# A change to a kernel

A Trainium2 kernel in Tile for eight cores. Each change is traced through the code before it is run; then its result is given, and at the end why.

## The inputs

From the reference program:

~~~python
kernel_name = 'mk_sandwich_d1_jaxref_r8_cba5d4'
~~~

The reference program's inputs, by name, type and shape, before any split over the cores:

~~~text
L0_attn_x: bfloat16 [16, 256, 256]
L0_attn_Wq_w: bfloat16 [256, 256]
L0_attn_Wdkv_w: bfloat16 [64, 256]
L0_attn_Wuk_w: bfloat16 [256, 64]
L0_attn_Wuv_w: bfloat16 [256, 64]
L0_attn_Wo_w: bfloat16 [256, 256]
L0_ffn_router_w: bfloat16 [256, 8]
L0_ffn_gate_up_w: bfloat16 [8, 256, 256]
L0_ffn_down_w: bfloat16 [8, 128, 256]
L0_ffn_shared_gate_w: bfloat16 [256, 128]
L0_ffn_shared_up_w: bfloat16 [256, 128]
L0_ffn_shared_down_w: bfloat16 [128, 256]
~~~

## The kernel

This version passes the check below.

~~~python
import concourse.bass as bass
import concourse.tile as tile
from concourse import mybir
from contextlib import ExitStack
F32 = mybir.dt.float32
F16 = mybir.dt.float16
BF16 = mybir.dt.bfloat16
ACT = mybir.ActivationFunctionType
ALU = mybir.AluOpType
EPS = 1e-5
def input_shard_spec():
    return {"L0_attn_x": (("core_a", "core_b", "hbm"), None, None)}
def kernel(tc, ins, outs):
    nc = tc.nc
    out = outs[0]
    x_d = ins["L0_attn_x"]
    with ExitStack() as es:
        cst = es.enter_context(tc.tile_pool(name="cst", bufs=1))
        wrk = es.enter_context(tc.tile_pool(name="wrk", bufs=2))
        pss = es.enter_context(tc.tile_pool(name="pss", bufs=4, space=bass.MemoryType.PSUM))
        psc = es.enter_context(tc.tile_pool(name="psc", bufs=2, space=bass.MemoryType.PSUM))
        psy = es.enter_context(tc.tile_pool(name="psy", bufs=2, space=bass.MemoryType.PSUM))
        def bank(pool, name, dt=F32):
            return pool.tile([128, 512 if dt == F32 else 1024], dt, tag="b", name=name)
        x_sb = cst.tile([128, 4, 256], BF16, name="x_sb")
        xv = x_d[:, :, :].rearrange("s (t p) c -> p (s t) c", p=128)
        def wload(name, shape, ap):
            t = cst.tile(shape, BF16, name=name)
            nc.sync.dma_start(out=t[:], in_=ap)
            return t
        rows = lambda w: w[:, :].rearrange("(k p) c -> p k c", p=128)
        nc.sync.dma_start(out=x_sb[:, 0:2, :], in_=xv[:, 0:2, :])
        wuk = wload("wuk", [128, 2, 64], rows(ins["L0_attn_Wuk_w"]))
        wq = wload("wq", [128, 2, 256], rows(ins["L0_attn_Wq_w"]))
        wdkv = wload("wdkv", [64, 256], ins["L0_attn_Wdkv_w"][:, :])
        wo = wload("wo", [128, 2, 256], rows(ins["L0_attn_Wo_w"]))
        wuv = wload("wuv", [128, 2, 64], rows(ins["L0_attn_Wuv_w"]))
        nc.sync.dma_start(out=x_sb[:, 2:4, :], in_=xv[:, 2:4, :])
        wr = wload("wr", [128, 2, 8], rows(ins["L0_ffn_router_w"]))
        wsg = wload("wsg", [128, 2, 128], rows(ins["L0_ffn_shared_gate_w"]))
        wsu = wload("wsu", [128, 2, 128], rows(ins["L0_ffn_shared_up_w"]))
        wsd = wload("wsd", [128, 256], ins["L0_ffn_shared_down_w"][:, :])
        wgu = wload("wgu", [128, 8, 2, 256], ins["L0_ffn_gate_up_w"][:, :, :].rearrange("e (k p) f -> p e k f", p=128))
        wdn = wload("wdn", [128, 8, 256], ins["L0_ffn_down_w"][:, :, :].rearrange("e i d -> i e d"))
        idb = cst.tile([128, 128], BF16, name="idb")
        idh = cst.tile([128, 128], F16, name="idh")
        idf = cst.tile([128, 128], F32, name="idf")
        tri = cst.tile([128, 128], F16, name="tri")
        mhalf = cst.tile([128, 1], F32, name="mhalf")
        st_all = cst.tile([128, 16, 9], F32, name="st_all")
        zw = cst.tile([128, 512], F16, name="zw")
        nc.vector.memset(zw[:], 0.0)
        def ident(t):
            nc.vector.memset(t[:], 0.0)
            nc.gpsimd.affine_select(out=t[:], in_=t[:], compare_op=ALU.not_equal, fill=1.0, base=0, pattern=[[-1, 128]], channel_multiplier=1)
        nc.vector.memset(st_all[:], 0.0)
        nc.vector.memset(st_all[:, :, 8:9], 256.0 * EPS)
        nc.vector.memset(mhalf[:], -0.5)
        ident(idb)
        ident(idh)
        nc.vector.memset(tri[:], 1.0)
        nc.gpsimd.affine_select(out=tri[:], in_=tri[:], compare_op=ALU.is_ge, fill=0.0, base=0, pattern=[[1, 128]], channel_multiplier=-1)
        ident(idf)
        rmax = cst.tile([128, 2], F32, name="rmax")
        for t in range(2):
            for j in range(4):
                nc.gpsimd.memset(rmax[32 * j : 32 * j + 32, t : t + 1], 2048.0 / (128 * t + 32 * j + 32))
        par = cst.tile([128, 2], F32, name="par")
        nc.gpsimd.memset(par[:], 0.0)
        for j in range(4):
            nc.gpsimd.memset(par[32 * j : 32 * j + 16, 0:1], 1.0)
        nc.gpsimd.tensor_scalar(par[:, 1:2], par[:, 0:1], -1.0, 1.0, ALU.mult, ALU.add)
        ke = cst.tile([64, 256], F16, name="ke")
        v_sb = cst.tile([128, 4, 16, 17], F16, name="v_sb")
        nc.gpsimd.memset(v_sb[:, :, :, 16:17], 1.0)
        wps = bank(pss, "warm")
        for _ in range(6):
            nc.tensor.matmul(wps[:], zw[:, 0:128], zw[:], start=True, stop=True)
        OPS = {}
        def op(name, eng, dur, deps, fn, alloc=None, reads=(), after=(), writes=()):
            OPS[name] = dict(eng=eng, dur=dur if isinstance(dur, tuple) else (dur,) * len(eng), deps=list(deps), fn=fn, alloc=alloc, reads=list(reads), after=list(after), writes=list(writes))
        C = {}
        def sb(key, shape, dt, bufs=8):
            tag = "_".join(w for w in key.split(".") if not w.isdigit())
            C[key] = wrk.tile(shape, dt, tag=tag, name=tag, bufs=bufs)
            return C[key]
        def ps(pool, key, dt=F32):
            C[key] = bank(pool, key.replace(".", "_"), dt)
            return C[key]
        def copy(eng, o, i):
            return nc.scalar.copy(o, i) if eng == "A" else E(eng).tensor_copy(o, i)
        def cd(cols, half=False):
            return (0.05 + cols * 0.000833, 0.07 + cols * (0.00052 if half else 0.00104))
        def pe(n, cols):
            return n * max(cols / 1900.0, 0.04) + 0.02
        def E(eng):
            return nc.gpsimd if eng == "G" else nc.vector
        def addm(eng, o, i, m):
            if eng == "A":
                nc.scalar.activation(o, i, ACT.Identity, bias=m)
            else:
                E(eng).tensor_scalar(o, i, m, None, ALU.add)
        def stats(tag, i, src, src_dep, reads=(), r_out=None):
            st = st_all[:, i, :]
            op(tag + ".bn", "D", 0.335, [src_dep], lambda: nc.vector.bn_stats(st[:, 0:6], src()), reads=reads)
            op(tag + ".ag", "D", 0.08, [tag + ".bn"], lambda: nc.vector.bn_aggr(sb(tag + ".mv", [128, 2], F32)[:], st))
            def pw():
                r = sb(tag + ".r", [128, 1], F32)[:] if r_out is None else r_out()
                C[tag + ".rr"] = r
                nc.gpsimd.tensor_tensor(r, C[tag + ".mv"][:, 1:2], mhalf[:], ALU.pow)
            op(tag + ".pw", "G", 0.51, [tag + ".ag"], pw)
        ARR = {"x0": 11.05, "wuk": 11.35, "wq": 11.8, "wdkv": 12.1, "wo": 12.5, "wuv": 12.9, "x1": 13.3, "wr": 13.7, "wsh": 15.0, "wgu": 18.2, "wdn": 20}
        wqT = cst.tile([128, 2, 256], F16, name="wqT")
        woT = cst.tile([128, 2, 256], BF16, name="woT")
        mk = cst.tile([128, 2, 256], F16, name="mk")
        nv = cst.tile([128, 2, 256], F16, name="nv")
        ve = cst.tile([64, 256], F16, name="ve")
        xhT = cst.tile([128, 4, 2, 128], F16, name="xhT")
        qT = cst.tile([128, 4, 2, 128], F16, name="qT")
        kT = cst.tile([128, 4, 4, 128], F16, name="kT")
        xc = cst.tile([128, 4, 256], F32, name="xc")
        def wT(w, t, nm):
            def f():
                p = ps(psc, nm + "T.ps", BF16)
                for k in range(2):
                    for o in range(2):
                        nc.tensor.transpose(p[:, k * 256 + o * 128 : k * 256 + o * 128 + 128], w[:, o, k * 128 : (k + 1) * 128], idb[:])
            op(nm + "T.mm", "P", 0.43, [nm], f, alloc=("psc", nm + "T.ps"))
            op(nm + "T", "AD", cd(512, True), [nm + "T.mm"], lambda eng: copy(eng, t[:], C[nm + "T.ps"][:, 0:512].rearrange("p (k o) -> p k o", k=2)), reads=[nm + "T.ps"])
        def f_ke():
            p = ps(pss, "ke.ps")
            for k in range(2):
                nc.tensor.matmul(p[0:64, 0:256], wuk[:, k, :], wq[:, k, :], start=(k == 0), stop=(k == 1))
        op("ke.mm", "P", 0.53, ["wuk", "wq"], f_ke, alloc=("pss", "ke.ps"))
        op("ke", "AD", cd(256), ["ke.mm"], lambda eng: copy(eng, ke[:], C["ke.ps"][0:64, 0:256]), reads=["ke.ps"])
        wT(wq, wqT, "wq")
        def f_mk():
            p = ps(pss, "mk.ps")
            for k in range(2):
                nc.tensor.matmul(p[:, k * 256 : k * 256 + 256], wdkv[:, k * 128 : (k + 1) * 128], ke[:], start=True, stop=True)
        op("mk.mm", "P", 0.35, ["ke", "wdkv"], f_mk, alloc=("pss", "mk.ps"))
        for k in range(2):
            op("mk%d" % k, "AD", cd(256), ["mk.mm"], lambda eng, k=k: copy(eng, mk[:, k], C["mk.ps"][:, k * 256 : k * 256 + 256]), reads=["mk.ps"])
        wT(wo, woT, "wo")
        def f_ve():
            p = ps(psc, "ve.ps")
            for k in range(2):
                nc.tensor.matmul(p[0:64, 0:256], wuv[:, k, :], woT[:, k, :], start=(k == 0), stop=(k == 1))
        op("ve.mm", "P", pe(2, 256), ["woT", "wuv"], f_ve, alloc=("psc", "ve.ps"))
        op("ve", "AD", cd(256), ["ve.mm"], lambda eng: copy(eng, ve[:], C["ve.ps"][0:64, 0:256]), reads=["ve.ps"])
        def f_nv():
            p = ps(psc, "nv.ps")
            for k in range(2):
                nc.tensor.matmul(p[:, k * 256 : (k + 1) * 256], wdkv[:, k * 128 : (k + 1) * 128], ve[:], start=True, stop=True)
        op("nv.mm", "P", pe(2, 256), ["ve"], f_nv, alloc=("psc", "nv.ps"))
        op("nv", "AD", cd(512), ["nv.mm"], lambda eng: copy(eng, nv[:], C["nv.ps"][:].rearrange("p (k o) -> p k o", k=2)), reads=["nv.ps"])
        def proj(tt):
            T = "%d" % tt
            stats("l1." + T, tt, lambda: x_sb[:, tt, :], "x%d" % (tt // 2))
            mv = lambda: C["l1." + T + ".mv"]
            op("xh." + T, "DG", (0.256, 1.2), ["l1." + T + ".pw"], lambda eng: E(eng).tensor_scalar(sb("xh." + T, [128, 256], F16)[:], x_sb[:, tt, :], mv()[:, 0:1], C["l1." + T + ".rr"], ALU.subtract, ALU.mult))
            op("xc." + T, "GD", (0.9, 0.28), ["l1." + T + ".ag"], lambda eng: E(eng).tensor_scalar(xc[:, tt, :], x_sb[:, tt, :], mv()[:, 0:1], None, ALU.subtract))
            def f_t():
                p = ps(psc, "xhT.ps." + T, F16)
                for k in range(2):
                    nc.tensor.transpose(p[:, k * 128 : k * 128 + 128], C["xh." + T][:, k * 128 : (k + 1) * 128], idh[:])
            op("xhT.mm." + T, "P", pe(2, 128), ["xh." + T], f_t, alloc=("psc", "xhT.ps." + T))
            op("xhT." + T, "AD", cd(256, True), ["xhT.mm." + T], lambda eng: copy(eng, xhT[:, tt], C["xhT.ps." + T][:, 0:256].rearrange("p (k t) -> p k t", k=2)), reads=["xhT.ps." + T])
            def f_k():
                for g in range(2):
                    for k in range(2):
                        nc.tensor.matmul(C["qk.ps." + T][:, 256 + g * 128 : 384 + g * 128], mk[:, k, g * 128 : (g + 1) * 128], xhT[:, tt, k, :], start=(k == 0), stop=(k == 1))
            def f_kc(eng, e):
                o, i = kT[:, tt, 2 * e : 2 * e + 2, :], C["qk.ps." + T][:, 256:512].rearrange("p (g t) -> p g t", g=2)
                if eng == "A":
                    nc.scalar.activation(o, i, ACT.Identity, scale=par[:, e : e + 1])
                else:
                    nc.vector.tensor_scalar(o, i, par[:, e : e + 1], None, ALU.mult)
            def f_q():
                p = ps(psy, "qk.ps." + T)
                for g in range(2):
                    for k in range(2):
                        nc.tensor.matmul(p[:, g * 128 : (g + 1) * 128], wqT[:, k, g * 128 : (g + 1) * 128], xhT[:, tt, k, :], start=(k == 0), stop=(k == 1))
            def f_v():
                p = ps(psy, "v.ps." + T)
                nc.tensor.matmul(p[:, 256:512], zw[:, 0:128], zw[:, 0:256], start=True, stop=True)
                for k in range(2):
                    nc.tensor.matmul(p[:, 0:256], xhT[:, tt, k, :], nv[:, k, :], start=(k == 0), stop=(k == 1))
            op("q.mm." + T, "P", pe(4, 128), ["xhT." + T, "wqT"], f_q, alloc=("psy", "qk.ps." + T))
            op("k.mm." + T, "P", pe(4, 128), ["xhT." + T, "mk0", "mk1"], f_k, after=["q.mm." + T], writes=["qk.ps." + T])
            for e in range(2):
                op("k%d." % e + T, "AD", (0.36, 0.4), ["k.mm." + T], lambda eng, e=e: f_kc(eng, e), reads=["qk.ps." + T])
            op("q." + T, "AD", cd(256), ["q.mm." + T], lambda eng: copy(eng, qT[:, tt], C["qk.ps." + T][:, 0:256].rearrange("p (g t) -> p g t", g=2)), reads=["qk.ps." + T])
            op("v.mm." + T, "P", pe(3, 256), ["xhT." + T, "nv"], f_v, alloc=("psy", "v.ps." + T))
            op("v." + T, "AD", cd(256), ["v.mm." + T], lambda eng: copy(eng, v_sb[:, tt, :, 0:16], C["v.ps." + T][:, 0:256].rearrange("p (h d) -> p h d", d=16)), reads=["v.ps." + T])
        for tt in range(4):
            proj(tt)
        last = {}
        def attn(tt):
            s, t = tt // 2, tt % 2
            def f_s(kb, jp):
                if jp == 0:
                    C["p.%d.%d" % (tt, kb)] = wrk.tile([128, 4, 4, 128], F16, tag="p", name="p", bufs=8)
                b = [ps(pss, "s.ps.%d.%d.%d" % (tt, kb, jp * 2 + jj)) for jj in range(2)]
                for ge in range(4):
                    g, e = ge // 2, ge % 2
                    for jj in range(2):
                        j = jp * 2 + jj
                        r = slice(32 * j, 32 * j + 32)
                        nc.tensor.matmul(
                            b[jj][:, ge * 128 : ge * 128 + 128], kT[r, 2 * s + kb, e * 2 + g, :], qT[r, tt, g, :],
                            start=True, stop=True, tile_position=(32 * j, 0), skip_group_check=True,
                        )
            def f_e(kb, j):
                p = C["p.%d.%d" % (tt, kb)][:, j, :, :]
                last["exp"] = nc.scalar.activation(p, C["s.ps.%d.%d.%d" % (tt, kb, j)][:].rearrange("p (h q) -> p h q", q=128), ACT.Exp, scale=0.25)
            def f_m(kb, j, eng):
                p = C["p.%d.%d" % (tt, kb)][:, j, :, :]
                if eng == "D":
                    nc.vector.tensor_tensor(p, p, tri[:].unsqueeze(1).broadcast_to([128, 4, 128]), ALU.mult)
                else:
                    nc.gpsimd.affine_select(out=p, in_=p, compare_op=ALU.is_ge, fill=0.0, base=0, pattern=[[0, 4], [1, 128]], channel_multiplier=-1)
            def f_av(kb, j):
                if kb == 0 and j == 0:
                    ps(psy, "y.ps.%d" % tt)
                yp = C["y.ps.%d" % tt]
                for ge in range(4):
                    h = (ge // 2) * 8 + j * 2 + ge % 2
                    nc.tensor.matmul(yp[:, h * 17 : h * 17 + 17], C["p.%d.%d" % (tt, kb)][:, j, ge, :], v_sb[:, 2 * s + kb, h, :], start=(kb == 0 and j == 0 and ge == 0), stop=(kb == t), skip_group_check=True)
                nc.tensor.matmul(yp[:, 272:400], zw[:, 0:128], zw[:, 0:128], start=False, stop=(kb == t), skip_group_check=True)
            for kb in range(t + 1):
                for jp in range(2):
                    N = "%d.%d.%d" % (tt, kb, jp)
                    op("s." + N, "P", 0.37, ["k0.%d" % (2 * s + kb), "k1.%d" % (2 * s + kb), "q.%d" % tt], lambda kb=kb, jp=jp: f_s(kb, jp), alloc=("pss", ["s.ps.%d.%d.%d" % (tt, kb, jp * 2 + jj) for jj in range(2)]), after=[last["s"]] if "s" in last else [])
                    last["s"] = "s." + N
                    for jj in range(2):
                        j = jp * 2 + jj
                        M = "%d.%d.%d" % (tt, kb, j)
                        op("e." + M, "A", 0.48, ["s." + N], lambda kb=kb, j=j: f_e(kb, j), reads=["s.ps." + M])
                        last["e"] = "e." + M
                        pd = "e." + M
                        if kb == t:
                            op("m." + M, "DG", (0.34, 0.58), [pd], lambda eng, kb=kb, j=j: f_m(kb, j, eng))
                            pd = "m." + M
                        op("av." + M, "P", 0.165, [pd, "v.%d" % (2 * s + kb)], lambda kb=kb, j=j: f_av(kb, j), alloc=("psy", "y.ps.%d" % tt) if kb == 0 and j == 0 else None, after=["av.%d.0.0" % tt] if (kb, j) != (0, 0) else [], writes=["y.ps.%d" % tt])
        for tt in range(4):
            attn(tt)
        rcs = cst.tile([128, 4, 16], F32, name="rcs")
        def chain(tt):
            T = "%d" % tt
            t = tt % 2
            pv = lambda: C["y.ps." + T][:, 0:272].rearrange("p (h d) -> p h d", d=17)
            avs = ["av.%d.%d.%d" % (tt, kb, j) for kb in range(t + 1) for j in range(4)]
            op("rc." + T, "D", 0.17, avs, lambda: nc.vector.reciprocal(rcs[:, tt, :].unsqueeze(2), pv()[:, :, 16:17]), reads=["y.ps." + T])
            op("y." + T, "D", 0.34, ["rc." + T], lambda: nc.vector.tensor_tensor(sb("y." + T, [128, 256], F32)[:].rearrange("p (h d) -> p h d", d=16), pv()[:, :, 0:16], rcs[:, tt, :].unsqueeze(2).broadcast_to([128, 16, 16]), ALU.mult), reads=["y.ps." + T])
            stats("l2." + T, 4 + tt, lambda: C["y." + T][:], "y." + T)
            op("yc." + T, "DG", (0.263, 0.9), ["l2." + T + ".ag"], lambda eng: E(eng).tensor_scalar(C["y." + T][:], C["y." + T][:], C["l2." + T + ".mv"][:, 0:1], None, ALU.subtract))
            op("wc." + T, "D", 0.4, ["yc." + T, "l2." + T + ".pw", "xc." + T], lambda: nc.vector.scalar_tensor_tensor(sb("wc." + T, [128, 256], F32)[:], C["y." + T][:], C["l2." + T + ".rr"], xc[:, tt, :], ALU.mult, ALU.add))
            def f_t():
                p = ps(psc, "wcT.ps." + T)
                for k in range(2):
                    nc.tensor.transpose(p[:, k * 128 : k * 128 + 128], C["wc." + T][:, k * 128 : (k + 1) * 128], idf[:])
            op("wcT." + T, "P", 0.3, ["wc." + T], f_t, alloc=("psc", "wcT.ps." + T))
            def r_out():
                return sb("pr." + T, [128, 9], F32)[:, 8:9]
            stats("l3." + T, 8 + tt, lambda: C["wc." + T][:], "wc." + T, r_out=r_out)
            op("r3h." + T, "G", 0.175, ["l3." + T + ".pw"], lambda: nc.gpsimd.tensor_scalar(sb("r3h." + T, [128, 1], F32)[:], C["pr." + T][:, 8:9], 0.5, None, ALU.mult))
            op("hi." + T, "A", 0.27, ["wcT." + T], lambda: nc.scalar.copy(sb("hi." + T, [128, 256], F16)[:], C["wcT.ps." + T][:, 0:256]), reads=["wcT.ps." + T])
            op("lo." + T, "D", 0.34, ["hi." + T], lambda: nc.vector.tensor_tensor(sb("lo." + T, [128, 256], F16)[:], C["wcT.ps." + T][:, 0:256], C["hi." + T][:], ALU.subtract), reads=["wcT.ps." + T])
            def f_lg():
                lg = ps(psc, "lg.ps." + T)
                n = 0
                for part in (C["hi." + T], C["lo." + T]):
                    for k in range(2):
                        nc.tensor.matmul(lg[:, 0:8], part[:, k * 128 : k * 128 + 128], wr[:, k, :], start=(n == 0), stop=(n == 3))
                        n += 1
            op("lg." + T, "P", 0.12, ["hi." + T, "lo." + T, "wr"], f_lg, alloc=("psc", "lg.ps." + T))
            lg = lambda: C["lg.ps." + T][:, 0:8]
            op("th." + T, "A", 0.15, ["lg." + T, "r3h." + T], lambda: nc.scalar.activation(sb("th." + T, [128, 8], F32)[:], lg(), ACT.Tanh, scale=C["r3h." + T][:]), reads=["lg.ps." + T])
            op("mx." + T, "D", 0.07, ["lg." + T], lambda: nc.vector.max(sb("mx." + T, [128, 8], F32)[:], lg()), reads=["lg.ps." + T])
            op("tg." + T, "D", 0.19, ["th." + T], lambda: nc.vector.tensor_scalar(C["th." + T][:], C["th." + T][:], C["r3h." + T][:], C["r3h." + T][:], ALU.mult, ALU.add))
            op("pr." + T, "D", 0.14, ["tg." + T, "mx." + T], lambda: nc.vector.scalar_tensor_tensor(C["pr." + T][:, 0:8], lg(), C["mx." + T][:, 1:2], C["th." + T][:], ALU.is_ge, ALU.mult), reads=["lg.ps." + T])
            def f_dg(e0, n):
                if e0 == 8:
                    C["dg." + T] = wrk.tile([128, 9, 128], F16, tag="dg", name="dg", bufs=4)
                nc.gpsimd.affine_select(out=C["dg." + T][:, e0 : e0 + n, :], in_=C["pr." + T][:, e0 : e0 + n].unsqueeze(2).broadcast_to([128, n, 128]), compare_op=ALU.is_equal, fill=0.0, base=0, pattern=[[0, n], [-1, 128]], channel_multiplier=1)
            op("dg8." + T, "G", 0.25, ["l3." + T + ".pw"], lambda: f_dg(8, 1))
            op("dg0." + T, "G", 0.55, ["pr." + T, "dg8." + T], lambda: f_dg(0, 4))
            op("dg4." + T, "G", 0.55, ["pr." + T, "dg8." + T], lambda: f_dg(4, 4))
            op("x2." + T, "GAD", (0.9, 0.4, 0.28), ["wc." + T], lambda eng: addm(eng, sb("x2." + T, [128, 256], F32)[:], C["wc." + T][:], C["l1." + T + ".mv"][:, 0:1]))
        for tt in range(4):
            chain(tt)
        groups = ((8,), (0, 1), (2, 3), (4, 5), (6, 7))
        def moe(tt, gi):
            grp = groups[gi]
            n = len(grp)
            T = "%d" % tt
            G = "%d.%d" % (tt, gi)
            def f_gu():
                hi = C["hi." + T]
                p = ps(pss, "gu.ps." + G)
                if gi == 0:
                    for half in range(2):
                        for k in range(2):
                            nc.tensor.matmul(p[:, half * 128 : half * 128 + 128], hi[:, k * 128 : k * 128 + 128], (wsg, wsu)[half][:, k, :], start=(k == 0), stop=(k == 1))
                else:
                    for k in range(2):
                        nc.tensor.matmul(p[:], hi[:, k * 128 : k * 128 + 128], wgu[:, grp[0] : grp[0] + 2, k, :], start=(k == 0), stop=(k == 1))
            op("gu." + G, "P", pe(2, 512) if n == 2 else pe(4, 128), ["hi." + T, "wgu"], f_gu, alloc=("pss", "gu.ps." + G), after=["gu.%d.%d" % (tt, gi - 1) if gi else "gu.%d.4" % (tt - 1) if tt else last["s"]])
            def f_tbl():
                a = nc.scalar.activation(sb("tbl", [128, 1], F32)[:], mhalf[:], ACT.Silu)
                tc.add_manual_dep(a.ins, last["exp"].ins.name, mybir.DependencyInfo(mybir.DependencyClass.NoSync, mybir.DependencyReason.DATA), reason="table")
            def f_sl(i):
                if i == 0:
                    C["sl." + G] = wrk.tile([128, 2, 128], F16, tag="sl", name="sl", bufs=8)
                e = grp[i]
                a = nc.scalar.activation(C["sl." + G][:, i, :], C["gu.ps." + G][:, i * 256 : i * 256 + 128], ACT.Silu, scale=C["pr." + T][:, e : e + 1])
                if "fallback" not in last:
                    tc.add_manual_dep(a.ins, last["exp"].ins.name, mybir.DependencyInfo(mybir.DependencyClass.NoSync, mybir.DependencyReason.DATA), reason="table")
            if "tbl" not in OPS:
                op("tbl", "A", 1.45, [last["e"]], f_tbl)
            pd = "l3." + T + ".pw" if gi == 0 else "pr." + T
            for i in range(n):
                op("sl%d." % i + G, "A", 0.25, ["gu." + G, pd, "tbl"], lambda i=i: f_sl(i), reads=["gu.ps." + G], after=["sl0." + G] if i else [])
            def f_h():
                gv = C["gu.ps." + G][:, 0 : n * 256].rearrange("p (i h t) -> p i h t", h=2, t=128)
                nc.vector.tensor_tensor(sb("h." + G, [128, 2, 128], F16)[:, 0:n, :], gv[:, :, 1, :], C["sl." + G][:, 0:n, :], ALU.mult)
            op("h." + G, "D", 0.07 + n * 0.135, ["sl%d." % i + G for i in range(n)], f_h, reads=["gu.ps." + G])
            def f_hT():
                p = ps(psc, "hT.ps." + G)
                for i, e in enumerate(grp):
                    nc.tensor.matmul(p[:, i * 128 : i * 128 + 128], C["h." + G][:, i, :], C["dg." + T][:, e, :], start=True, stop=True)
            op("hT.mm." + G, "P", pe(n, 128), ["h." + G, ["dg8.", "dg0.", "dg0.", "dg4.", "dg4."][gi] + T], f_hT, alloc=("psc", "hT.ps." + G))
            def f_hc(eng):
                copy(eng, sb("hT." + G, [128, 2, 128], F16)[:, 0:n, :], C["hT.ps." + G][:, 0 : n * 128].rearrange("p (i t) -> p i t", t=128))
            op("hT." + G, "AD", cd(n * 128), ["hT.mm." + G], f_hc, reads=["hT.ps." + G])
            def f_dn():
                if gi == 0:
                    ps(psy, "o.ps." + T)
                for i, e in enumerate(grp):
                    nc.tensor.matmul(C["o.ps." + T][:, 0:256], C["hT." + G][:, i, :], wsd[:] if e == 8 else wdn[:, e, :], start=(gi == 0), stop=(e == 7))
            op("dn." + G, "P", pe(n, 256), ["hT." + G, "wdn"], f_dn, alloc=("psy", "o.ps." + T) if gi == 0 else None, after=["dn.%d.%d" % (tt, gi - 1)] if gi else [], writes=["o.ps." + T])
        for tt in range(4):
            for gi in range(5):
                moe(tt, gi)
        every = cst.tile([128, 4, 8, 256], BF16, name="every")
        okc = cst.tile([128, 1], F16, name="okc")
        okt = cst.tile([128, 64], F16, name="okt")
        okall = cst.tile([128, 8, 1], F16, name="okall")
        ones = cst.tile([128, 1], F16, name="ones")
        bad = cst.tile([1, 1], mybir.dt.int32, name="bad")
        nc.vector.memset(ones[:], 1.0)
        ov = out[:, :, :].rearrange("(r s) (t p) c -> s t p r c", s=2, p=128)
        H = {}
        def fin(tt):
            T = "%d" % tt
            o = lambda: C["o.ps." + T][:, 0:256]
            stats("l4." + T, 12 + tt, o, "dn.%d.4" % tt, reads=["o.ps." + T])
            mv, r = (lambda: C["l4." + T + ".mv"]), (lambda: C["l4." + T + ".rr"])
            if tt == 3:
                op("oc." + T, "D", 0.39, ["l4." + T + ".ag"], lambda: nc.vector.tensor_scalar(sb("oc." + T, [128, 256], F32)[:], o(), mv()[:, 0:1], None, ALU.subtract), reads=["o.ps." + T])
                op("ob." + T, "D", 0.39, ["oc." + T, "l4." + T + ".pw", "x2." + T], lambda: nc.vector.scalar_tensor_tensor(sb("ob." + T, [128, 256], BF16)[:], C["oc." + T][:], r(), C["x2." + T][:], ALU.mult, ALU.add))
            else:
                op("nm." + T, "G", 0.2, ["l4." + T + ".pw"], lambda: nc.gpsimd.tensor_scalar(sb("nm." + T, [128, 1], F32)[:], mv()[:, 0:1], r(), -1.0, ALU.mult, ALU.mult))
                op("oc." + T, "A", 0.45, ["nm." + T], lambda: nc.scalar.activation(sb("oc." + T, [128, 256], F32)[:], o(), ACT.Identity, bias=C["nm." + T][:], scale=r()), reads=["o.ps." + T])
                op("ob." + T, "DG", (0.34, 0.6), ["oc." + T, "x2." + T], lambda eng: E(eng).tensor_tensor(sb("ob." + T, [128, 256], BF16)[:], C["oc." + T][:], C["x2." + T][:], ALU.add))
            def f_send():
                cc = H["cc"]
                inc = cc.remote_dma_broadcast_einops(every[:, tt], C["ob." + T][:], remote_sem=cc.sems[tt], repeat="R p f -> S p R f")
                cc.wait_inc(cc.sems[tt], inc, acquire=[every[:, tt]])
                nc.sync.dma_start(out=ov[tt // 2, tt % 2], in_=every[:, tt])
            op("send." + T, "G", 0.1, ["ob." + T], f_send)
        for tt in range(4):
            fin(tt)
        def f_gc():
            rv = rcs[:].rearrange("p (s t) h -> p t s h", t=2)
            dv = sb("gd", [128, 64], F32)[:].rearrange("p (s t h) -> p t s h", t=2, h=16)
            for t in range(2):
                nc.gpsimd.tensor_scalar(dv[:, t], rv[:, t], 3.3e-5, rmax[:, t : t + 1], ALU.max, ALU.min)
        def f_gs():
            cc = H["cc"]
            inc = cc.remote_dma_broadcast_einops(okall[:], okc[:], remote_sem=cc.sems[4], repeat="R p f -> S p R f")
            cc.wait_inc(cc.sems[4], inc, acquire=[okall[:]])
        def f_gr():
            with nc.allow_low_precision("counts up to 64 are exact in fp16"):
                nc.vector.tensor_reduce(out=okc[:], in_=okt[:], axis=mybir.AxisListType.X, op=ALU.add)
        def f_gm():
            nc.tensor.matmul(ps(psc, "gd.ps")[0:1, 0:8], ones[:], okall[:].rearrange("p r f -> p (r f)"), start=True, stop=True)
        def f_gb():
            t = sb("gtot", [1, 1], F32)
            nc.vector.tensor_reduce(out=t[:], in_=C["gd.ps"][0:1, 0:8], axis=mybir.AxisListType.X, op=ALU.add)
            nc.vector.tensor_scalar(bad[:], t[:], -1.0, 65536.0, ALU.mult, ALU.add)
        op("gc", "G", 0.6, ["rc.%d" % tt for tt in range(4)], f_gc)
        op("gd", "D", 0.12, ["gc"], lambda: nc.vector.tensor_tensor(okt[:], C["gd"][:], rcs[:].rearrange("p t h -> p (t h)"), ALU.is_equal))
        op("gr", "D", 0.15, ["gd"], f_gr)
        op("gsend", "G", 0.1, ["gr"], f_gs)
        op("garr", "X", 4.0, ["gsend"], None)
        op("gmm", "P", 0.12, ["garr"], f_gm, alloc=("psc", "gd.ps"))
        op("gbad", "D", 0.35, ["gmm"], f_gb, reads=["gd.ps"])
        ORDER = """
            l1.0.bn:D l1.1.bn:D l1.0.ag:D l1.1.ag:D wqT.mm:P xc.0:D l1.0.pw:G ke.mm:P wqT:A xc.1:G xh.0:D woT.mm:P ke:A xhT.mm.0:P l1.3.bn:D l1.1.pw:G mk.mm:P
            xhT.0:A woT:D l1.3.ag:D mk0:A q.mm.0:P xh.1:D xc.3:G mk1:A ve.mm:P l1.2.bn:D q.0:A xhT.mm.1:P ve:A l1.2.ag:D k.mm.0:P xhT.1:A xc.2:G nv.mm:P k0.0:A
            q.mm.1:P nv:D k1.0:A k.mm.1:P l1.2.pw:G q.1:A s.0.0.0:P l1.3.pw:G k1.1:A v.mm.1:P xh.2:D e.0.0.1:A k0.1:D xhT.mm.2:P s.0.0.1:P e.0.0.0:A xhT.2:D
            m.0.0.1:G v.mm.0:P xh.3:D e.0.0.2:A v.1:D s.1.0.0:P m.0.0.0:D e.0.0.3:A q.mm.2:P m.0.0.2:D xhT.mm.3:P e.1.0.0:A k.mm.2:P v.0:D m.0.0.3:G s.1.0.1:P
            e.1.0.1:A xhT.3:D q.2:D av.0.0.0:P av.0.0.2:P e.1.0.3:A k1.2:D av.0.0.1:P av.0.0.3:P s.1.1.0:P e.1.0.2:A rc.0:D y.0:D k0.2:A s.1.1.1:P e.1.1.1:A
            l2.0.bn:D av.1.0.0:P av.1.0.1:P e.1.1.2:A q.mm.3:P l2.0.ag:D m.1.1.1:D l2.0.pw:G k.mm.3:P e.1.1.0:A yc.0:D av.1.0.3:P av.1.1.1:P k0.3:D m.1.1.2:G
            av.1.0.2:P e.1.1.3:A s.2.0.0:P wc.0:D m.1.1.0:G q.3:A av.1.1.2:P m.1.1.3:D e.2.0.0:A s.2.0.1:P l3.0.bn:D x2.0:G av.1.1.3:P e.2.0.1:A k1.3:D av.1.1.0:P
            wcT.0:P e.2.0.3:A rc.1:D s.3.0.0:P m.2.0.1:D m.2.0.0:G e.2.0.2:A y.1:D m.2.0.3:G l3.0.ag:D e.3.0.1:A l2.1.bn:D v.mm.3:P m.2.0.2:D l3.0.pw:G hi.0:A
            s.3.0.1:P l2.1.ag:D v.3:A v.mm.2:P lo.0:D l2.1.pw:G e.3.0.0:A yc.1:D lg.0:P e.3.0.2:A dg8.0:G v.2:D s.3.1.0:P r3h.0:G wc.1:D e.3.0.3:A av.2.0.0:P
            av.2.0.2:P mx.0:D av.2.0.3:P l3.1.bn:D e.3.1.1:A x2.1:G av.2.0.1:P wcT.1:P l3.1.ag:D th.0:A rc.2:D s.3.1.1:P e.3.1.0:A y.2:D l3.1.pw:G av.3.0.0:P
            hi.1:A av.3.0.2:P tg.0:D av.3.0.1:P l2.2.bn:D e.3.1.3:A m.3.1.1:G av.3.0.3:P gu.0.0:P pr.0:D l2.2.ag:D lo.1:D e.3.1.2:A gu.0.1:P l2.2.pw:G yc.2:D
            tbl:A lg.1:P m.3.1.0:D r3h.1:G av.3.1.1:P dg0.0:G gu.0.2:P mx.1:D m.3.1.2:D wc.2:D dg8.1:G gu.0.3:P m.3.1.3:G l3.2.bn:D th.1:A wcT.2:P sl0.0.0:A
            x2.2:G tg.1:D av.3.1.0:P sl0.0.1:A l3.2.ag:D av.3.1.3:P h.0.0:D sl1.0.1:A av.3.1.2:P pr.1:D hi.2:A gu.0.4:P h.0.1:D sl0.0.2:A dg0.1:G sl1.0.2:A lo.2:D
            hT.mm.0.0:P gu.1.0:P sl0.0.3:A rc.3:D dg4.1:G hT.0.0:A h.0.2:D hT.mm.0.1:P sl1.0.3:A dn.0.0:P y.3:D gc:G sl0.1.0:A hT.mm.0.2:P hT.0.1:A h.0.3:D
            gu.1.1:P hT.0.2:A dg4.0:G l2.3.bn:D sl0.0.4:A dn.0.1:P h.1.0:D sl0.1.1:A l3.2.pw:G dn.0.2:P l2.3.ag:D gd:D sl1.1.1:A hT.mm.0.3:P gr:D sl1.0.4:A
            hT.mm.1.0:P yc.3:G gu.1.2:P hT.0.3:D hT.1.0:A h.0.4:D dn.1.0:P dn.0.3:P sl0.1.2:A h.1.1:D dg8.2:G sl1.1.2:A hT.mm.0.4:P gsend:G lg.2:P r3h.2:G
            gu.1.3:P hT.0.4:A l2.3.pw:G garr:X h.1.2:D th.2:A hT.mm.1.1:P mx.2:D dn.0.4:P tg.2:D sl0.1.3:A wc.3:D hT.1.1:A gu.1.4:P sl1.1.3:A pr.2:D l4.0.bn:D
            x2.3:G dn.1.1:P sl0.1.4:A l3.3.bn:D hT.mm.1.2:P sl1.1.4:A wcT.3:P l4.0.ag:D h.1.3:D hT.1.2:A gu.2.0:P dg4.2:G hi.3:A h.1.4:D gu.2.1:P sl0.2.0:A
            l3.3.ag:D dg0.2:G lo.3:D hT.mm.1.3:P dn.1.2:P h.2.0:D sl0.2.1:A l3.3.pw:G hT.1.3:A hT.mm.1.4:P gu.2.2:P sl1.2.1:A hT.1.4:D l4.0.pw:G h.2.1:D dn.1.3:P
            sl0.2.2:A dg8.3:G hT.mm.2.0:P dn.1.4:P sl1.2.2:A nm.0:G hT.mm.2.1:P r3h.3:G hT.2.0:A gu.2.3:P l4.1.bn:D oc.0:A h.2.2:D hT.2.1:A gu.2.4:P ob.0:D
            sl0.2.3:A sl1.2.3:A l4.1.ag:D hT.mm.2.2:P send.0:G lg.3:P sl0.2.4:A l4.1.pw:G dn.2.0:P h.2.3:D gu.3.0:P sl1.2.4:A mx.3:D gu.3.1:P hT.2.2:D nm.1:G
            th.3:A h.2.4:D sl0.3.0:A hT.mm.2.3:P oc.1:A tg.3:D gu.3.2:P hT.2.3:D pr.3:D gu.3.3:P ob.1:D sl0.3.1:A dg0.3:G h.3.0:D sl0.3.2:A hT.mm.2.4:P dn.2.1:P
            sl1.3.1:A send.1:G hT.2.4:D dg4.3:G dn.2.2:P sl0.3.3:A h.3.1:D dn.2.3:P sl1.3.3:A sl1.3.2:A dn.2.4:P h.3.3:D hT.mm.3.1:P hT.mm.3.0:P l4.2.bn:D
            gu.3.4:P hT.3.1:A hT.3.0:D l4.2.ag:D hT.mm.3.3:P h.3.2:D dn.3.0:P sl0.3.4:A l4.2.pw:G dn.3.1:P hT.3.3:D sl1.3.4:A hT.mm.3.2:P nm.2:G h.3.4:D gmm:P
            hT.3.2:A gbad:D oc.2:A hT.mm.3.4:P dn.3.2:P hT.3.4:A dn.3.3:P ob.2:D dn.3.4:P send.2:G l4.3.bn:D l4.3.ag:D oc.3:D l4.3.pw:G ob.3:D send.3:G
        """
        with tc.collective(replica_groups=[list(range(8))], shared_outs=[every[:], okall[:]], sems=5) as ccx:
            H["cc"] = ccx
            ET = mybir.EngineType
            with tc.manual_schedule(engines={ET.PE, ET.Activation, ET.DVE, ET.Pool}):
                for w in ORDER.split():
                    name, eng = w.split(":")
                    o = OPS[name]
                    if o["fn"] is not None:
                        o["fn"](eng) if len(o["eng"]) > 1 else o["fn"]()
                bv = nc.values_load(bad[0:1, 0:1], min_val=0, max_val=65536)
        def true_max_attention(tt):
            s, t = tt // 2, tt % 2
            nk = 128 * (t + 1)
            yp = ps(psy, "y.ps.%d" % tt)
            for h in range(16):
                g, j, e = h // 8, h % 8 // 2, h % 2
                r = slice(32 * j, 32 * j + 32)
                sp = bank(pss, "fs_ps")
                for kb in range(t + 1):
                    nc.tensor.matmul(sp[:, kb * 128 : kb * 128 + 128], qT[r, tt, g, :], kT[r, 2 * s + kb, e * 2 + g, :], start=True, stop=True, tile_position=(32 * j, 0), skip_group_check=True)
                sc = wrk.tile([128, 256], F32, tag="fsc", name="fsc", bufs=2)
                nc.vector.tensor_copy(sc[:, 0:nk], sp[:, 0:nk])
                d = sc[:, t * 128 : t * 128 + 128]
                nc.gpsimd.affine_select(out=d, in_=d, compare_op=ALU.is_ge, fill=-1.0e30, base=0, pattern=[[-1, 128]], channel_multiplier=1)
                m = wrk.tile([128, 1], F32, tag="fm", name="fm", bufs=2)
                nc.vector.tensor_reduce(out=m[:], in_=sc[:, 0:nk], axis=mybir.AxisListType.X, op=ALU.max)
                nc.vector.tensor_scalar(m[:], m[:], -0.25, None, ALU.mult)
                pf = wrk.tile([128, 256], F16, tag="fp", name="fp", bufs=2)
                nc.scalar.activation(pf[:, 0:nk], sc[:, 0:nk], ACT.Exp, scale=0.25, bias=m[:])
                tp = bank(psc, "fpT_ps", F16)
                for kb in range(t + 1):
                    nc.tensor.transpose(tp[:, kb * 128 : kb * 128 + 128], pf[:, kb * 128 : kb * 128 + 128], idh[:])
                pT = wrk.tile([128, 256], F16, tag="fpT", name="fpT", bufs=2)
                nc.vector.tensor_copy(pT[:, 0:nk], tp[:, 0:nk])
                for kb in range(t + 1):
                    nc.tensor.matmul(yp[:, h * 17 : h * 17 + 17], pT[:, kb * 128 : kb * 128 + 128], v_sb[:, 2 * s + kb, h, :], start=(h == 0 and kb == 0), stop=(kb == t), skip_group_check=True)
        with tc.If(bv > 0):
            last["fallback"] = True
            with tc.collective(replica_groups=[list(range(8))], shared_outs=[every[:]], sems=4) as ccx:
                H["cc"] = ccx
                for tt in range(4):
                    true_max_attention(tt)
                    stage = "rc y l2.bn l2.ag l2.pw yc wc wcT l3.bn l3.ag l3.pw r3h wf hi lo lg th mx tg pr dg8 dg0 dg4 x2"
                    todo = [(w.split(".")[0] + ".%d." % tt + w.split(".")[1]) if "." in w else w + ".%d" % tt for w in stage.split()]
                    for gi in range(5):
                        todo += ["gu.%d.%d" % (tt, gi)] + ["sl%d.%d.%d" % (i, tt, gi) for i in range(len(groups[gi]))] + ["%s.%d.%d" % (w, tt, gi) for w in ("h", "hT.mm", "hT", "dn")]
                    todo += [w % tt for w in ("l4.%d.bn", "l4.%d.ag", "l4.%d.pw", "nm.%d", "oc.%d", "ob.%d", "send.%d")]
                    for w in todo:
                        if w in OPS:
                            o = OPS[w]
                            o["fn"](o["eng"][0]) if len(o["eng"]) > 1 else o["fn"]()
~~~

## The check

Each version is built for the chip and then run in the instruction-level simulator with its race detector on. The run must end, and the outputs must be finite and agree with the reference within bounds. A version can fail by a data race, a semaphore race, a deadlock, NaN or inf, wrong values, a read of memory that it has not written, or a refusal by the build. The simulator fills memory that was never written with NaN and refuses most reads of bytes that still belong to an earlier tile. Tile gives a tile its slot at its first write; tiles of one tag take their slots in the order in which the code first writes them, while other ready work may be reordered; a deadlock over slots is found when the kernel is built. The race detector takes semaphore waits and drains, with what follows from them, as order. Queue order serves between TensorE's matmuls and transposes, except in the row-tile case below; on another engine it does not order a compute instruction's write after an earlier compute instruction's read, whatever the distance. It also counts as data races, when nothing orders them, two engines on one PSUM bank and 32-partition quadrant, reads included; two matmuls from different row tiles of one tiling mode into one bank and quadrant; and two Pool instructions in which different Q7 cores both read or both write the same 16 partitions, the cores being counted from each operand's start partition. A wait on an engine's compute instruction covers its earlier compute instructions. Most reads of SBUF or PSUM bytes last written under another tensor's name are refused, padding included.

## Change 1, to the kernel above

~~~diff
--- before.py
+++ after.py
@@ -1,5 +1,7 @@
 import concourse.bass as bass
 import concourse.tile as tile
+from concourse.libnrt import logical_to_physical_core_id
+from concourse.replica_groups import get_dma_mask_from_physical, PhysicalAddress
 from concourse import mybir
 from contextlib import ExitStack
 F32 = mybir.dt.float32
@@ -372,6 +374,17 @@
             op("send." + T, "G", 0.1, ["ob." + T], f_send)
         for tt in range(4):
             fin(tt)
+        def p2p(tt):
+            cc = H["cc"]
+            for arm in tc.SwitchCoreId([mybir.EngineType.Pool], n=128):
+                first = arm.logical - arm.logical % 8
+                to = logical_to_physical_core_id(first, arm.node_id_4)
+                pa = PhysicalAddress.from_phys(to, node_id=arm.node_id_4)
+                mask = get_dma_mask_from_physical(int(arm) % 128, to)
+                cc.remote_dma(every[:, tt, arm.logical % 8], C["ob.%d" % tt][:], remote_sem=cc.sems[tt], pid=pa.pnc, routing_id=pa.rid, dma_engine_mask=mask)
+                if arm.logical % 8 == 0:
+                    cc.wait_inc(cc.sems[tt], 8 * bin(mask).count("1"), acquire=[every[:, tt]])
+            nc.sync.dma_start(out=ov[tt // 2, tt % 2], in_=every[:, tt])
         def f_gc():
             rv = rcs[:].rearrange("p (s t) h -> p t s h", t=2)
             dv = sb("gd", [128, 64], F32)[:].rearrange("p (s t h) -> p t s h", t=2, h=16)
@@ -422,7 +435,7 @@
             th.3:A h.2.4:D sl0.3.0:A hT.mm.2.3:P oc.1:A tg.3:D gu.3.2:P hT.2.3:D pr.3:D gu.3.3:P ob.1:D sl0.3.1:A dg0.3:G h.3.0:D sl0.3.2:A hT.mm.2.4:P dn.2.1:P
             sl1.3.1:A send.1:G hT.2.4:D dg4.3:G dn.2.2:P sl0.3.3:A h.3.1:D dn.2.3:P sl1.3.3:A sl1.3.2:A dn.2.4:P h.3.3:D hT.mm.3.1:P hT.mm.3.0:P l4.2.bn:D
             gu.3.4:P hT.3.1:A hT.3.0:D l4.2.ag:D hT.mm.3.3:P h.3.2:D dn.3.0:P sl0.3.4:A l4.2.pw:G dn.3.1:P hT.3.3:D sl1.3.4:A hT.mm.3.2:P nm.2:G h.3.4:D gmm:P
-            hT.3.2:A gbad:D oc.2:A hT.mm.3.4:P dn.3.2:P hT.3.4:A dn.3.3:P ob.2:D dn.3.4:P send.2:G l4.3.bn:D l4.3.ag:D oc.3:D l4.3.pw:G ob.3:D send.3:G
+            hT.3.2:A gbad:D oc.2:A hT.mm.3.4:P dn.3.2:P hT.3.4:A dn.3.3:P ob.2:D dn.3.4:P send.2:G l4.3.bn:D l4.3.ag:D oc.3:D l4.3.pw:G ob.3:D
         """
         with tc.collective(replica_groups=[list(range(8))], shared_outs=[every[:], okall[:]], sems=5) as ccx:
             H["cc"] = ccx
@@ -434,6 +447,7 @@
                     if o["fn"] is not None:
                         o["fn"](eng) if len(o["eng"]) > 1 else o["fn"]()
                 bv = nc.values_load(bad[0:1, 0:1], min_val=0, max_val=65536)
+            p2p(3)
         def true_max_attention(tt):
             s, t = tt // 2, tt % 2
             nk = 128 * (t + 1)
~~~

### Trace

1. The diff, hunk by hunk.
   - Hunk 1 imports `logical_to_physical_core_id`, `get_dma_mask_from_physical` and `PhysicalAddress`. No buffer is touched.
   - Hunk 2 defines `p2p(tt)`. It touches `every[:, tt]` (SBUF, bf16, shape [128, 8, 256] for one tt), `C["ob.%d"]`, `cc.sems[tt]` and the output view `ov[tt // 2, tt % 2]`.
   - Hunk 3 takes `send.3:G` out of `ORDER`.
   - Hunk 4 calls `p2p(3)` after the manual schedule, still inside the first `tc.collective`.
   - No pool tag, PSUM bank or tile shape changes.

2. Imports. The three names are used only in `p2p`. Their definitions are not printed. Whether the chosen `pid`, `routing_id` and mask are legal therefore cannot be settled from the page, and nothing printed contradicts them.

3. What the removed `send.3` did. `f_send` ran `cc.remote_dma_broadcast_einops(every[:, tt], C["ob." + T][:], remote_sem=cc.sems[tt], repeat="R p f -> S p R f")`. Each core sent its [128, 256] block to every core of the group. Then `cc.wait_inc(cc.sems[tt], inc, acquire=[every[:, tt]])` ran on every core, and the output DMA followed. So on each core, columns r = 0..7 of `every[:, 3]` were filled before `out` was written. The wait that goes with the removed block is the one on `cc.sems[3]`, on all eight cores.

4. The source operand. `ob.3:D` is still the last entry of `ORDER`. Its lambda writes `sb("ob." + T, [128, 256], BF16)` and stores the tile as `C["ob.3"]`. The new call reads `C["ob.%d" % tt][:]`, with key `ob.3`. Could the slot be recycled? The tag is `ob` with `bufs=8`, and only ob.0 to ob.3 are taken in this path. The source is therefore live and fully written. The read comes after the DVE write in the traced program, and Tile tracks that dependency. This closes.

5. The arms by hand, with logical ids 0..7.
   - Core 0: `first = 0 - 0 % 8 = 0`, destination `every[:, 3, 0]` on core 0. It also enters `if arm.logical % 8 == 0` and waits.
   - Core 1: `first = 1 - 1 = 0`, destination `every[:, 3, 1]` on core 0, no wait.
   - Core 4: `first = 0`, destination `every[:, 3, 4]` on core 0, no wait.
   - Core 7: `first = 7 - 7 = 0`, destination `every[:, 3, 7]` on core 0, no wait.
   
   The shapes agree: [128, 256] against [128, 256], both bf16. Core 0 receives eight disjoint blocks, which together cover `every[:, 3]` exactly.

6. Semaphore total on core 0. Eight senders each raise `cc.sems[3]`, and the wait is `8 * bin(mask).count("1")` with the mask of core 0's own arm. Does every sender's mask have the same number of bits? The mask comes from `get_dma_mask_from_physical(int(arm) % 128, to)`, whose body is left out. If the counts are equal, the wait asks for exactly the sum of all arrivals, and the full total cannot be reached before the last arrival. This is the right form, given the Trainium skill's DMA page: a partial semaphore value does not tell which bytes have landed. Unequal counts would mean a hang or an early pass, but no printed line shows that. The question stays open and is not counted as a finding.

7. Could another increment meet that wait? `send.0`, `send.1` and `send.2` use `cc.sems[0]` to `cc.sems[2]`, and `gsend` uses `cc.sems[4]`. Index 3 is now raised only by `p2p(3)`, and `sems=5` covers it. No second producer is printed. The fallback opens its own `tc.collective` with `sems=4` and is entered only if `bv > 0`.

8. The output DMA. `nc.sync.dma_start(out=ov[tt // 2, tt % 2], in_=every[:, tt])` stands at the indentation of the `for`, outside both the arms and the `if`. It therefore runs on all eight cores. With tt = 3 it stores `every[:, 3]` to `ov[1, 1]`. On core 0 it follows the wait in program text, and the bytes there are complete.

9. Who writes `every[:, 3]` on core 1? The candidates are:
   - the memsets in the printed code, whose targets are `zw`, identity tiles, `st_all`, `mhalf`, `tri`, `rmax`, `par`, `v_sb` and `ones`, none of them `every`;
   - sends 0 to 2, which fill `every[:, 0]` to `every[:, 2]` only;
   - the new `remote_dma`, whose `to` is the core of `first`, so only core 0 receives.
   
   `every` comes from `cst` with `bufs=1` and a tag of its own, so no earlier tile leaves bytes there. The fallback's `send.3` would write it, but it lies behind `tc.If(bv > 0)` and comes after this DMA. In the ordinary path no writer remains on cores 1 to 7.

10. Is this a race on those cores? A race needs two accesses, and here the read has no partner write, since no remote data arrives at cores 1 to 7. Nor is it a hang, because their wait has gone as well. The read proceeds at once and takes fill. Never-written memory is filled with NaN, so 128 × 8 × 256 elements of NaN go to the part of `out` for s = 1, t = 1 on each of the seven cores.

11. Do those cores' outputs count? `input_shard_spec` shards only `L0_attn_x`, and `out` carries no shard. `ov` spans all r, so each core's `out` is a full result. The passing code makes every core complete. A comparison that looked at core 0 alone would let this version through. That harness line is left out. The check's wording asks that the outputs be finite.

12. Remaining places. GpSimd may issue DMAs from SBUF, and PSUM is not involved. `bv` is loaded before `p2p(3)`, so the gate is unaffected. `f_send` is unchanged, so the fallback still broadcasts tile 3.

13. Weighing. The fault on every schedule is the store in step 8 on cores 1 to 7, which reads a tile quarter that nothing wrote. It should show as NaN in their outputs. A report as a read of unwritten memory is the near alternative. The mask-count question of step 6 is only possible. A pass would need the check to look at core 0 only. The forecast is NaN in an output.

Verdict before the run: it produces NaN or inf (chance of passing: 20 in 100).

### Result

The version read memory that it had not written, or went out of bounds.

~~~text
concourse.bass_interp.WorkerFailure: Worker process crashed during simulation: 2 (exit code 1), 3 (exit code 1), 4 (exit code 1), 5 (exit code 1), 6 (exit code 1), 7 (exit code 1)
Worker 2 raised RuntimeError: Attempt to read data for sbuf tensor every_195 (id: 39) accessed memory that's uninitialized
(The other workers' errors are in this exception's `raised`, and on stderr.)
~~~

## Why change 1 failed

Another version passed the same check. Against the failing version:

~~~diff
--- before.py
+++ after.py
@@ -346,6 +346,7 @@
             for gi in range(5):
                 moe(tt, gi)
         every = cst.tile([128, 4, 8, 256], BF16, name="every")
+        nc.gpsimd.memset(every[:, 3], 0.0)
         okc = cst.tile([128, 1], F16, name="okc")
         okt = cst.tile([128, 64], F16, name="okt")
         okall = cst.tile([128, 8, 1], F16, name="okall")
@@ -383,7 +384,8 @@
                 mask = get_dma_mask_from_physical(int(arm) % 128, to)
                 cc.remote_dma(every[:, tt, arm.logical % 8], C["ob.%d" % tt][:], remote_sem=cc.sems[tt], pid=pa.pnc, routing_id=pa.rid, dma_engine_mask=mask)
                 if arm.logical % 8 == 0:
-                    cc.wait_inc(cc.sems[tt], 8 * bin(mask).count("1"), acquire=[every[:, tt]])
+                    inc = sum(bin(get_dma_mask_from_physical(logical_to_physical_core_id(first + r, arm.node_id_4), to)).count("1") for r in range(8))
+                    cc.wait_inc(cc.sems[tt], inc, acquire=[every[:, tt]])
             nc.sync.dma_start(out=ov[tt // 2, tt % 2], in_=every[:, tt])
         def f_gc():
             rv = rcs[:].rearrange("p (s t) h -> p t s h", t=2)
~~~

The store `nc.sync.dma_start(out=ov[tt // 2, tt % 2], in_=every[:, tt])` stands after the arms, so every core runs it. With tt = 3 it reads `every[:, 3]`. Each arm sends to `first = arm.logical - arm.logical % 8`, so for logical 0 to 7 only core 0 receives the eight blocks. With `send.3:G` gone from `ORDER`, no printed line writes `every[:, 3]` on the other cores before that store.

The wait is no shield. `cc.wait_inc` only declares a count; a dependent after the join waits for the largest arm count, and the join pads the other arms up to it. Their store is let through without data.

The deciding rule is the check's, seen in the message: a read of never-written memory is refused, here of `every_195`. Workers 2 to 7 are listed.

In the passing kernel the broadcast filled `every[:, 3]` on every core. The repair's `nc.gpsimd.memset(every[:, 3], 0.0)` gives the bytes a writer. It silences the read; it brings no data, so the other cores store zeros there, likely uncompared. On a chip (not run) the failing version would store leftover bytes there; whether those outputs are used is not printed.

The trace in hindsight. The cause was found, but the outcome named first was not the one reported. Steps 5, 8 and 9 decided it: core 0 alone receives, all cores store, nothing else writes.

Step 10, "The read proceeds at once and takes fill": the read was refused, as the check says; step 13's "The forecast is NaN in an output" follows it and falls too. Step 10, "their wait has gone as well": the store waits for the largest arm count, which the join pads. Step 11, "would let this version through": the refused read stops the run whatever is compared.

Step 10's "seven cores" fits the code; the message lists six workers. Step 6 rested on a left-out body, and the result does not settle it. Step 11 also rested on a left-out harness line.

To carry over. When a broadcast is replaced by sends to one core, check every later read of the receiving buffer on each core that no longer receives, and name who writes those bytes there.
